# Layer-0 tick tables re-spaced, Vector-engine steps run one tick behind the scan, and the residual-input load moved ahead of its tile

A Trainium2 kernel in raw Bass, reviewed for correctness before it was run.

## The reference

~~~python
import numpy as np
import jax
import jax.numpy as jnp
def _softmax(x, axis=-1):
    return jax.nn.softmax(x, axis=axis)
def _gelu(x):
    return jax.nn.gelu(x, approximate=True)
def _silu(x):
    return jax.nn.silu(x)
def _sigmoid(x):
    return jax.nn.sigmoid(x)
def _layernorm(x, axis=-1, eps=1e-5):
    m = jnp.mean(x, axis=axis, keepdims=True)
    v = jnp.var(x, axis=axis, keepdims=True)
    return (x - m) / jnp.sqrt(v + eps)
def _scatter_add(tgt, idx, src, axis=0):
    return tgt.at[idx].add(src)
def _segment_sum(src, seg, n):
    return jax.ops.segment_sum(src, seg, n)
kernel_name = 'mk_conv_seq_d2_conv_nhwc256_87b617'
def setup_inputs(seed: int = 0):
    np.random.seed(seed)
    _w = jnp.asarray
    def _rec_inputs():
        import jax
        import jax.numpy as jnp
        _gk = jax.random.key(seed)
        x = -0.0002928 + 1 * jax.random.normal(jax.random.fold_in(_gk, 1), (4, 64, 64, 256), jnp.float32)
        return x
    x = _rec_inputs()
    def _L0_conv_setup():
        import jax, jax.numpy as jnp
        import numpy as np
        import math
        DIM = 256
        INNER = 384
        DSTATE = 8
        DTRANK = 48
        WS = 2
        B, H, W = (4, 64, 64)
        EPS = 1e-05
        def _layernorm(x, g, b):
            mu = jnp.mean(x, axis=-1, keepdims=True)
            var = jnp.mean(jnp.square(x - mu), axis=-1, keepdims=True)
            return (x - mu) * jax.lax.rsqrt(var + EPS) * g + b
        def _window_partition(x, ws):
            b, h, w, c = x.shape
            x = x.reshape(b, h // ws, ws, w // ws, ws, c).transpose(0, 1, 3, 2, 4, 5)
            return x.reshape(-1, ws * ws, c)
        def _window_unpartition(x, ws, h, w, b):
            c = x.shape[-1]
            x = x.reshape(b, h // ws, w // ws, ws, ws, c).transpose(0, 1, 3, 2, 4, 5)
            return x.reshape(b, h, w, c)
        def _light_s6(x, xproj_W, dt_W, dt_b, A_log, D):
            proj = x @ xproj_W
            dt_raw = proj[..., :DTRANK]
            b_st = proj[..., DTRANK:DTRANK + DSTATE]
            c_st = proj[..., DTRANK + DSTATE:]
            dt = jax.nn.silu(dt_raw @ dt_W + dt_b)
            a = -jnp.exp(A_log)
            dA = jnp.exp(dt[..., None] * a)
            dBx = dt[..., None] * b_st[:, :, None, :] * x[..., None]
            def step(state, inp):
                dA_t, dBx_t, c_t = inp
                state = dA_t * state + dBx_t
                y = jnp.einsum('bcn,bn->bc', state, c_t)
                return (state, y)
            state0 = jnp.zeros((x.shape[0], x.shape[2], DSTATE), x.dtype)
            _, ys = jax.lax.scan(step, state0, (dA.transpose(1, 0, 2, 3), dBx.transpose(1, 0, 2, 3), c_st.transpose(1, 0, 2)))
            y = ys.transpose(1, 0, 2)
            return y + x * D
        key = jax.random.key(seed)
        ks = jax.random.split(key, 16)
        s = 0.02
        a = jnp.tile(jnp.arange(1, DSTATE + 1, dtype=jnp.float32)[None, :], (INNER, 1))
        A_log = jnp.log(a)
        dt_bias = jnp.full((INNER,), math.log(math.expm1(0.1)), dtype=jnp.float32)
        return {'x': jax.random.normal(ks[0], (B, H, W, DIM), jnp.float32), 'norm_g': jnp.ones((DIM,), jnp.float32), 'norm_b': jnp.zeros((DIM,), jnp.float32), 'in_proj_W': jax.random.normal(ks[1], (DIM, 2 * INNER), jnp.float32) * s, 'fwd_xproj_W': jax.random.normal(ks[2], (INNER, DTRANK + 2 * DSTATE), jnp.float32) * s, 'fwd_dt_W': jax.random.normal(ks[3], (DTRANK, INNER), jnp.float32) * s, 'fwd_dt_b': dt_bias, 'fwd_A_log': A_log, 'fwd_D': jnp.ones((INNER,), jnp.float32), 'bwd_xproj_W': jax.random.normal(ks[4], (INNER, DTRANK + 2 * DSTATE), jnp.float32) * s, 'bwd_dt_W': jax.random.normal(ks[5], (DTRANK, INNER), jnp.float32) * s, 'bwd_dt_b': dt_bias, 'bwd_A_log': A_log, 'bwd_D': jnp.ones((INNER,), jnp.float32), 'dw_kernel': jax.random.normal(ks[6], (3, 3, 1, INNER), jnp.float32) * s, 'pw_W': jax.random.normal(ks[7], (INNER, INNER), jnp.float32) * s, 'gate': jnp.zeros((INNER,), jnp.float32), 'out_W': jax.random.normal(ks[8], (INNER, DIM), jnp.float32) * s, 'norm2_g': jnp.ones((DIM,), jnp.float32), 'norm2_b': jnp.zeros((DIM,), jnp.float32), 'fuse_W1': jax.random.normal(ks[9], (DIM, 2 * DIM), jnp.float32) * s, 'fuse_b1': jnp.zeros((2 * DIM,), jnp.float32), 'fuse_W2': jax.random.normal(ks[10], (2 * DIM, DIM), jnp.float32) * s, 'fuse_b2': jnp.zeros((DIM,), jnp.float32)}
    _L0_conv_all = _L0_conv_setup()
    _L0_conv_in = {k: v for k, v in _L0_conv_all.items() if k in ('norm_g', 'norm_b', 'in_proj_W', 'fwd_xproj_W', 'fwd_dt_W', 'fwd_dt_b', 'fwd_A_log', 'fwd_D', 'bwd_xproj_W', 'bwd_dt_W', 'bwd_dt_b', 'bwd_A_log', 'bwd_D', 'dw_kernel', 'pw_W', 'gate', 'out_W', 'norm2_g', 'norm2_b', 'fuse_W1', 'fuse_b1', 'fuse_W2', 'fuse_b2', )}
    del _L0_conv_all
    def _L1_conv_setup():
        import jax, jax.numpy as jnp
        import numpy as np
        B, H, W, C = (8, 64, 64, 256)
        CK = C // 8
        key = jax.random.key(seed)
        ks = jax.random.split(key, 10)
        s = lambda fan_in: 1.0 / np.sqrt(fan_in)
        return {'x': jax.random.normal(ks[0], (B, H, W, C), dtype=jnp.float32), 'Wf': jax.random.normal(ks[1], (C, CK), dtype=jnp.float32) * s(C), 'bf': jnp.zeros((CK,), dtype=jnp.float32), 'Wg': jax.random.normal(ks[2], (C, CK), dtype=jnp.float32) * s(C), 'bg': jnp.zeros((CK,), dtype=jnp.float32), 'Wh': jax.random.normal(ks[3], (C, C), dtype=jnp.float32) * s(C), 'bh': jnp.zeros((C,), dtype=jnp.float32), 'Wo': jax.random.normal(ks[4], (C, C), dtype=jnp.float32) * s(C), 'bo': jnp.zeros((C,), dtype=jnp.float32), 'gamma': jax.random.normal(ks[5], (1,), dtype=jnp.float32)}
    _L1_conv_all = _L1_conv_setup()
    _L1_conv_in = {k: v for k, v in _L1_conv_all.items() if k in ('Wf', 'bf', 'Wg', 'bg', 'Wh', 'bh', 'Wo', 'bo', 'gamma', )}
    del _L1_conv_all
    return {
        "x": x,
        "L0_conv_norm_g": _L0_conv_in["norm_g"],
        "L0_conv_norm_b": _L0_conv_in["norm_b"],
        "L0_conv_in_proj_W": _L0_conv_in["in_proj_W"],
        "L0_conv_fwd_xproj_W": _L0_conv_in["fwd_xproj_W"],
        "L0_conv_fwd_dt_W": _L0_conv_in["fwd_dt_W"],
        "L0_conv_fwd_dt_b": _L0_conv_in["fwd_dt_b"],
        "L0_conv_fwd_A_log": _L0_conv_in["fwd_A_log"],
        "L0_conv_fwd_D": _L0_conv_in["fwd_D"],
        "L0_conv_bwd_xproj_W": _L0_conv_in["bwd_xproj_W"],
        "L0_conv_bwd_dt_W": _L0_conv_in["bwd_dt_W"],
        "L0_conv_bwd_dt_b": _L0_conv_in["bwd_dt_b"],
        "L0_conv_bwd_A_log": _L0_conv_in["bwd_A_log"],
        "L0_conv_bwd_D": _L0_conv_in["bwd_D"],
        "L0_conv_dw_kernel": _L0_conv_in["dw_kernel"],
        "L0_conv_pw_W": _L0_conv_in["pw_W"],
        "L0_conv_gate": _L0_conv_in["gate"],
        "L0_conv_out_W": _L0_conv_in["out_W"],
        "L0_conv_norm2_g": _L0_conv_in["norm2_g"],
        "L0_conv_norm2_b": _L0_conv_in["norm2_b"],
        "L0_conv_fuse_W1": _L0_conv_in["fuse_W1"],
        "L0_conv_fuse_b1": _L0_conv_in["fuse_b1"],
        "L0_conv_fuse_W2": _L0_conv_in["fuse_W2"],
        "L0_conv_fuse_b2": _L0_conv_in["fuse_b2"],
        "L1_conv_Wf": _L1_conv_in["Wf"],
        "L1_conv_bf": _L1_conv_in["bf"],
        "L1_conv_Wg": _L1_conv_in["Wg"],
        "L1_conv_bg": _L1_conv_in["bg"],
        "L1_conv_Wh": _L1_conv_in["Wh"],
        "L1_conv_bh": _L1_conv_in["bh"],
        "L1_conv_Wo": _L1_conv_in["Wo"],
        "L1_conv_bo": _L1_conv_in["bo"],
        "L1_conv_gamma": _L1_conv_in["gamma"],
    }
def reference(x, L0_conv_norm_g, L0_conv_norm_b, L0_conv_in_proj_W, L0_conv_fwd_xproj_W, L0_conv_fwd_dt_W, L0_conv_fwd_dt_b, L0_conv_fwd_A_log, L0_conv_fwd_D, L0_conv_bwd_xproj_W, L0_conv_bwd_dt_W, L0_conv_bwd_dt_b, L0_conv_bwd_A_log, L0_conv_bwd_D, L0_conv_dw_kernel, L0_conv_pw_W, L0_conv_gate, L0_conv_out_W, L0_conv_norm2_g, L0_conv_norm2_b, L0_conv_fuse_W1, L0_conv_fuse_b1, L0_conv_fuse_W2, L0_conv_fuse_b2, L1_conv_Wf, L1_conv_bf, L1_conv_Wg, L1_conv_bg, L1_conv_Wh, L1_conv_bh, L1_conv_Wo, L1_conv_bo, L1_conv_gamma):
    import jax
    import jax.numpy as jnp
    def _L0_conv_ref(x, norm_g, norm_b, in_proj_W, fwd_xproj_W, fwd_dt_W, fwd_dt_b, fwd_A_log, fwd_D, bwd_xproj_W, bwd_dt_W, bwd_dt_b, bwd_A_log, bwd_D, dw_kernel, pw_W, gate, out_W, norm2_g, norm2_b, fuse_W1, fuse_b1, fuse_W2, fuse_b2):
        import jax, jax.numpy as jnp
        import numpy as np
        import math
        DIM = 256
        INNER = 384
        DSTATE = 8
        DTRANK = 48
        WS = 2
        B, H, W = (4, 64, 64)
        EPS = 1e-05
        def _layernorm(x, g, b):
            mu = jnp.mean(x, axis=-1, keepdims=True)
            var = jnp.mean(jnp.square(x - mu), axis=-1, keepdims=True)
            return (x - mu) * jax.lax.rsqrt(var + EPS) * g + b
        def _window_partition(x, ws):
            b, h, w, c = x.shape
            x = x.reshape(b, h // ws, ws, w // ws, ws, c).transpose(0, 1, 3, 2, 4, 5)
            return x.reshape(-1, ws * ws, c)
        def _window_unpartition(x, ws, h, w, b):
            c = x.shape[-1]
            x = x.reshape(b, h // ws, w // ws, ws, ws, c).transpose(0, 1, 3, 2, 4, 5)
            return x.reshape(b, h, w, c)
        def _light_s6(x, xproj_W, dt_W, dt_b, A_log, D):
            proj = x @ xproj_W
            dt_raw = proj[..., :DTRANK]
            b_st = proj[..., DTRANK:DTRANK + DSTATE]
            c_st = proj[..., DTRANK + DSTATE:]
            dt = jax.nn.silu(dt_raw @ dt_W + dt_b)
            a = -jnp.exp(A_log)
            dA = jnp.exp(dt[..., None] * a)
            dBx = dt[..., None] * b_st[:, :, None, :] * x[..., None]
            def step(state, inp):
                dA_t, dBx_t, c_t = inp
                state = dA_t * state + dBx_t
                y = jnp.einsum('bcn,bn->bc', state, c_t)
                return (state, y)
            state0 = jnp.zeros((x.shape[0], x.shape[2], DSTATE), x.dtype)
            _, ys = jax.lax.scan(step, state0, (dA.transpose(1, 0, 2, 3), dBx.transpose(1, 0, 2, 3), c_st.transpose(1, 0, 2)))
            y = ys.transpose(1, 0, 2)
            return y + x * D
        b, h, w, _ = x.shape
        shortcut = x
        x_norm = _layernorm(x, norm_g, norm_b)
        xz = x_norm @ in_proj_W
        x_proj, z = (xz[..., :INNER], xz[..., INNER:])
        windows = _window_partition(x_proj, WS)
        y_fwd = _light_s6(windows, fwd_xproj_W, fwd_dt_W, fwd_dt_b, fwd_A_log, fwd_D)
        y_bwd = jnp.flip(_light_s6(jnp.flip(windows, 1), bwd_xproj_W, bwd_dt_W, bwd_dt_b, bwd_A_log, bwd_D), 1)
        y_ssm = _window_unpartition(0.5 * (y_fwd + y_bwd), WS, h, w, b)
        y_dw = jax.lax.conv_general_dilated(x_proj, dw_kernel, window_strides=(1, 1), padding='SAME', feature_group_count=INNER, dimension_numbers=('NHWC', 'HWIO', 'NHWC'))
        y_conv = jax.nn.gelu(y_dw @ pw_W, approximate=False)
        alpha = jax.nn.sigmoid(gate)
        y = alpha * y_ssm + (1.0 - alpha) * y_conv
        y = y * jax.nn.silu(z) @ out_W
        x_out = shortcut + y
        h2 = _layernorm(x_out, norm2_g, norm2_b)
        fuse = jax.nn.gelu(h2 @ fuse_W1 + fuse_b1, approximate=False) @ fuse_W2 + fuse_b2
        return x_out + fuse
    def _L1_conv_ref(x, Wf, bf, Wg, bg, Wh, bh, Wo, bo, gamma):
        import jax, jax.numpy as jnp
        import numpy as np
        B, H, W, C = (8, 64, 64, 256)
        CK = C // 8
        b, h, w, c = x.shape
        n = h * w
        xf = x.reshape(b, n, c)
        f = xf @ Wf + bf
        g = xf @ Wg + bg
        hh = xf @ Wh + bh
        scores = jnp.einsum('bnd,bmd->bnm', g, f)
        attn = jax.nn.softmax(scores, axis=-1)
        o = jnp.einsum('bnm,bmc->bnc', attn, hh)
        o = o @ Wo + bo
        out = gamma * o + xf
        return out.reshape(b, h, w, c)
    def _gn(v, G=32, eps=1e-5):
        B_, H_, W_, C_ = v.shape
        g = v.reshape(B_, H_, W_, G, C_ // G)
        m = jnp.mean(g, axis=(1, 2, 4), keepdims=True)
        s = jnp.var(g, axis=(1, 2, 4), keepdims=True)
        return ((g - m) / jnp.sqrt(s + eps)).reshape(v.shape)
    def _ln_c(v, eps=1e-6):
        m = jnp.mean(v, axis=-1, keepdims=True)
        s = jnp.var(v, axis=-1, keepdims=True)
        return (v - m) / jnp.sqrt(s + eps)
    def _ln_t(v, eps=1e-5):
        m = jnp.mean(v, axis=-1, keepdims=True)
        s = jnp.var(v, axis=-1, keepdims=True)
        return (v - m) / jnp.sqrt(s + eps)
    def _to_tokens(v):
        B_, H_, W_, C_ = v.shape
        return v.reshape(B_, H_ * W_, C_)
    def _from_tokens(t, like):
        return t.reshape(like.shape)
    x = _L0_conv_ref(x, L0_conv_norm_g, L0_conv_norm_b, L0_conv_in_proj_W, L0_conv_fwd_xproj_W, L0_conv_fwd_dt_W, L0_conv_fwd_dt_b, L0_conv_fwd_A_log, L0_conv_fwd_D, L0_conv_bwd_xproj_W, L0_conv_bwd_dt_W, L0_conv_bwd_dt_b, L0_conv_bwd_A_log, L0_conv_bwd_D, L0_conv_dw_kernel, L0_conv_pw_W, L0_conv_gate, L0_conv_out_W, L0_conv_norm2_g, L0_conv_norm2_b, L0_conv_fuse_W1, L0_conv_fuse_b1, L0_conv_fuse_W2, L0_conv_fuse_b2)
    x = _L1_conv_ref(x, L1_conv_Wf, L1_conv_bf, L1_conv_Wg, L1_conv_bg, L1_conv_Wh, L1_conv_bh, L1_conv_Wo, L1_conv_bo, L1_conv_gamma)
    return x
_drawn_inputs = setup_inputs
def setup_inputs(seed=0):
    import zlib
    import numpy as np
    out = dict(_drawn_inputs(seed))
    spreads = {'L0_conv_norm_g': (1.0, 0.2),
     'L0_conv_norm_b': (0.0, 0.1),
     'L0_conv_fwd_dt_b': (-2.2521684169769287, 0.2),
     'L0_conv_fwd_D': (1.0, 0.2),
     'L0_conv_bwd_dt_b': (-2.2521684169769287, 0.2),
     'L0_conv_bwd_D': (1.0, 0.2),
     'L0_conv_gate': (0.0, 0.1),
     'L0_conv_norm2_g': (1.0, 0.2),
     'L0_conv_norm2_b': (0.0, 0.1),
     'L0_conv_fuse_b1': (0.0, 0.1),
     'L0_conv_fuse_b2': (0.0, 0.1),
     'L1_conv_bf': (0.0, 0.1),
     'L1_conv_bg': (0.0, 0.1),
     'L1_conv_bh': (0.0, 0.1),
     'L1_conv_bo': (0.0, 0.1)}
    factors = {}
    for name, (base, spread) in spreads.items():
        noise = np.random.default_rng([zlib.crc32(name.encode()), seed]).standard_normal(out[name].shape)
        drawn = base * np.exp(spread * noise) if base else spread * noise
        out[name] = jnp.asarray(drawn.astype(out[name].dtype))
    for name, factor in factors.items():
        out[name] = (out[name] * factor).astype(out[name].dtype)
    return out
~~~

## The kernel before

This version passed the check below.

Parts that the change does not touch are left out, as marked.

~~~python
from contextlib import ExitStack
import concourse.bass as bass
from concourse import mybir
ALU = mybir.AluOpType
ACT = mybir.ActivationFunctionType
AX = mybir.AxisListType
F32 = mybir.dt.float32
F32R = mybir.dt.float32r
P = 128
B, H, W, C = 4, 64, 64, 256
INNER = 384
STATES = 8
RANK = 48
CK = C // 8
EPS = 1e-5
KB = C // P
CB = INNER // P
TOK = 512
TILES = B * H * W // TOK
PER_IMAGE = H * W // TOK
ROWS = TOK // W
T = 4
SPLIT = 3 * CK
TICKS = 48
OWN = {
    0: ["dtb0"], 1: ["dtb1"], 2: ["dtb2"], 3: ["z0"], 4: ["z1"], 5: ["z2"],
    8: ["conv0a"], 9: ["conv0b"], 11: ["conv0c"], 12: ["utb0", "utb1"], 13: ["utb2", "utb3"],
    14: ["conv1a"], 15: ["conv1b"], 17: ["conv1c"], 20: ["conv2a"], 21: ["conv2b"], 22: ["conv2c"],
    26: ["pw0"], 28: ["pw1"], 30: ["pw2"],
}
NEXT = {
    8: ["ln1_stats"], 9: ["ln1_mean"], 12: ["ln1_std"], 14: ["ln1_rstd"], 15: ["ln1_shift"], 16: ["ln1_norm"],
    19: ["xnt0", "xnt1", "xnth"], 23: ["proj"], 24: ["bct"], 25: ["gd_mul"], 26: ["gd_sum"],
    31: ["inx0"], 32: ["inx1"], 33: ["inx2", "inx3"], 34: ["inx4"], 35: ["inx5"],
    36: ["dtf0"], 37: ["dtf1"], 38: ["dtf2"], 42: ["utf0"], 43: ["utf1"], 44: ["utf2"], 45: ["utf3"],
}
BACK = {
    0: ["yt0"], 1: ["yt1"], 2: ["yt2"], 6: ["out0"], 7: ["out1"], 10: ["ln2_stats"], 11: ["ln2_mean"],
    12: ["ln2_std"], 13: ["ln2_rstd"], 14: ["ln2_shift"], 15: ["ln2_norm"], 16: ["h2t0"], 18: ["h2t1"],
    24: ["w10"], 25: ["w11"], 27: ["w12"], 29: ["w13"], 34: ["w20"], 37: ["w21"],
    39: ["x1t0"], 40: ["x1t1"], 42: ["fg0"], 44: ["v0"], 46: ["v1"],
}
DECAYS_AT = [0, 6, 12, 18, 24, 31, 36, 42]
def steps_in_order(*tables):
    return [s for tick in range(TICKS) for table in tables for s in table.get(tick, [])]
NOT_PSUM = ("ln1", "ln2", "gd")
def psum_jobs(*tables):
    return [s.removesuffix("c") for s in steps_in_order(*tables)
            if not s.startswith(NOT_PSUM) and not (s.startswith("conv") and s[-1] in "ab")]
NEXT_JOBS, OWN_JOBS, FRONT_JOBS = psum_jobs(NEXT), psum_jobs(OWN), psum_jobs(OWN, NEXT)
BACK_JOBS = psum_jobs(BACK)
FRONT_BANKS, BACK_BANKS, DECAY_BANKS = 3, 2, 3
BY_DVE = ("yt", "out", "w2", "v")
SPLIT_JOBS = 3
PAIR_OPS = [["p1a"], ["p1b", "s1a"], ["s1b", "p2a", "y1a"], ["p2b", "s2a", "y1b"], ["p3a", "s2b", "y2a"],
            ["p3b", "y3a", "y2b", "y3b"]]
PAIR_LIST = [op for tick in PAIR_OPS for op in tick]
PAIRS = STATES // 2
FIRST_OPS = 2
DIR_OPS = PAIRS * len(PAIR_LIST) + FIRST_OPS
TILE_OPS = 2 * DIR_OPS
FILLS = 6
def exact(k):
    return isinstance(k, int)
def iteration_of(tile, step):
    return tile - 1 if step in NEXT_JOBS else tile
def jobs_of(it):
    if exact(it) and it == -1:
        return NEXT_JOBS
    return OWN_JOBS if exact(it) and it == TILES - 1 else FRONT_JOBS
def jobs_before(it):
    return 0 if exact(it) and it == -1 else len(FRONT_JOBS) * it + len(NEXT_JOBS)
def front_job(tile, step):
    it = iteration_of(tile, step)
    return jobs_before(it) + jobs_of(it).index(step) + 1
def front_bank(tile, step):
    return jobs_of(iteration_of(tile, step)).index(step) % FRONT_BANKS
def bank_user_before(tile, step):
    it = iteration_of(tile, step)
    at = jobs_of(it).index(step)
    if at >= FRONT_BANKS:
        return jobs_before(it) + at - FRONT_BANKS + 1, jobs_of(it)[at - FRONT_BANKS]
    if exact(it) and it == -1:
        return None, None
    jobs = jobs_of(it - 1) if exact(it) else FRONT_JOBS
    last = max(j for j in range(len(jobs)) if j % FRONT_BANKS == at)
    return jobs_before(it) - len(jobs) + last + 1, jobs[last]
def back_job(g, step):
    return len(BACK_JOBS) * g + BACK_JOBS.index(step) + 1
def emptied(g, step):
    dve = step.startswith(BY_DVE)
    same = [s for s in BACK_JOBS if s.startswith(BY_DVE) == dve]
    return dve, len(same) * g + same.index(step) + 1
def state_op(k, d, pair, op):
    at = PAIR_LIST.index(op) + 1
    if pair > 0:
        at += FIRST_OPS
    else:
        at += (PAIR_LIST.index(op) >= 1) + (PAIR_LIST.index(op) >= 3)
    return TILE_OPS * k + DIR_OPS * d + pair * len(PAIR_LIST) + at
def token_of(d, j):
    return j if d == 0 else T - 1 - j
def layer0(nc, keep, x, w, f_d, g_d, v_d, xres_d):
    ctx = ExitStack()
    with ctx:
        def sb(name, shape, dt=F32):
            return ctx.enter_context(nc.sbuf_tensor(name, shape, dt))
        def sem(name):
            return ctx.enter_context(nc.semaphore(name))
# ... lines 110 to 136 left out
        eps = sb("eps", [P, 1])
        edge = sb("edge", [P, 2 * TILES])
        b2_bc = sb("b2_bc", [P, C])
        res_bc = keep["res_bc"]
# ... lines 141 to 162 left out
        conv_sb = y_ch
        xb = sb("xb", [P, T, C])
        stats2 = sb("stats2", [P, T, 6])
        mv2 = sb("mv2", [P, T, 2])
# ... lines 167 to 175 left out
        psF = [ctx.enter_context(nc.psum_tensor(f"psF{i}", [P, 512], F32)) for i in range(FRONT_BANKS)]
        psB = [ctx.enter_context(nc.psum_tensor(f"psB{i}", [P, 512], F32)) for i in range(BACK_BANKS)]
        psD = [ctx.enter_context(nc.psum_tensor(f"psD{i}", [P, 512], F32)) for i in range(DECAY_BANKS)]
        prepare(nc, w, locals())
        x_tok = x.rearrange("b (j wr dr) (wc dc) c -> (b j) dr dc wr wc c", wr=ROWS // 2, dr=2, dc=2)
        x_row = x.rearrange("b h w c -> (b h) w c")
        x_loaded = sem("x_loaded")
# ... lines 183 to 196 left out
        y_half = sem("y_half")
        xb_loaded = sem("xb_loaded")
        stats2_ok = sem("stats2_ok")
        std2_ok = sem("std2_ok")
        bias2_ok = sem("bias2_ok")
        back_full = sem("back_full")
        back_dve = sem("back_dve")
        back_act = sem("back_act")
        fg_high = sem("fg_high")
        fg_ok = sem("fg_ok")
        v_high = sem("v_high")
        fg_stored = sem("fg_stored")
        v_stored = sem("v_stored")
        res_stored = sem("res_stored")
        apart = sem("apart")
        def ticks(k, part):
            for tick in range(TICKS):
                todo = []
                if part in ("all", "tail", "noback"):
                    todo += [(s, k, "own") for s in OWN.get(tick, [])]
                if part in ("all", "front", "noback"):
                    todo += [(s, k + 1, "next") for s in NEXT.get(tick, [])]
                if part in ("all", "tail", "back"):
                    todo += [(s, k - 1, "back") for s in BACK.get(tick, [])]
                yield tick, todo
        def iterations(eng, body, after=2):
            body(-1, 1, "front")
            body(0, 0, "noback")
            body(1, 1, "all")
            with eng.Fori(0, (TILES - 2 - after) // 2) as j:
                body(2 * j + 2, 0, "all")
                body(2 * j + 3, 1, "all")
            for k in range(TILES - after, TILES - 1):
                body(k, k % 2, "all")
            body(TILES - 1, 1, "tail")
            body(TILES, 0, "back")
        block = ctx.enter_context(nc.Block())
        @block.sync
        def _(sp):
            def load_front(f):
                for t in range(T):
                    sp.dma_start(xf[:, t, :], x_tok[f, t // 2, t % 2]).then_inc(x_loaded, 16)
                above = 0 if exact(f) and f == 0 else ROWS * f - 1
                below = B * H - 1 if exact(f) and f == TILES - 1 else ROWS * f + ROWS
                sp.dma_start(xf[0:W, T, :], x_row[above]).then_inc(x_loaded, 16)
                sp.dma_start(xf[W:P, T, :], x_row[below]).then_inc(x_loaded, 16)
            load_front(0)
            def body(k, par, part):
                g = k - 1
                if part in ("all", "tail", "back"):
                    if not exact(g) or g > 0:
                        sp.wait_ge(res_stored, 16 * g)
                        sp.wait_ge(back_full, back_job(g - 1, "x1t1"))
                    for t in range(T):
                        sp.dma_start(xb[:, t, :], x_tok[g, t // 2, t % 2]).then_inc(xb_loaded, 16)
                if part in ("all", "front", "noback") and not (exact(k) and k + 2 > TILES - 1):
                    sp.wait_ge(front_full, front_job(k + 1, "xnth"))
                    load_front(k + 2)
                if part in ("all", "tail", "back"):
                    sp.wait_ge(back_dve, emptied(g, "w21")[1])
                    sp.dma_start(xres_d[g], xb[:, :, :]).then_inc(res_stored, 16)
                    sp.wait_ge(fg_ok, g + 1)
                    for dst, r0, parts in ((f_d, 0, (fg_hi, fg_hi, fg_lo)), (g_d, CK, (fg_hi, fg_lo, fg_hi))):
                        for i, src in enumerate(parts):
                            sp.dma_start(dst[g, i * CK:(i + 1) * CK, :],
                                         src[r0:r0 + CK, :].bitcast(F32)).then_inc(fg_stored, 16)
                    for i in range(2):
                        sp.wait_ge(back_dve, emptied(g, f"v{i}")[1])
                        sp.dma_start(v_d[g, :, 2 * i:2 * i + 2, :], v_st[:, i, :, :].bitcast(F32)).then_inc(v_stored, 16)
            iterations(sp, body, after=4)
            sp.wait_ge(res_stored, 16 * TILES)
            sp.wait_ge(fg_stored, 96 * TILES)
            sp.wait_ge(v_stored, 32 * TILES)
        @block.tensor
        def _(pe):
            def turn(out, in_):
                return pe.transpose(out, in_, ident[:, :])
            def front(step, f, par):
                if step.startswith(NOT_PSUM):
                    return
                kind, i = (step, "") if step in ("proj", "bct", "xnth") else (step[:-1], step[-1])
                job = step
                if step.startswith("conv"):
                    kind, i = "conv", step[4]
                    job = "conv" + i
                bank = psF[front_bank(f, job)]
                n, user = bank_user_before(f, job)
                if n is not None and not (kind == "conv" and step[-1] != "a"):
                    pe.wait_ge(front_out, n)
                    if user.startswith("xnt"):
                        pe.wait_ge(split_ok, SPLIT_JOBS * (iteration_of(f, job) + 2))
                if kind == "xnt":
                    if i == "0":
                        pe.wait_ge(stats1_ok, 5 * f + 5)
                    for t in range(T):
                        mm = turn(bank[:, t * P:(t + 1) * P], xf[:, t, int(i) * P:int(i) * P + P])
                elif kind == "xnth":
                    for kb in range(KB):
                        mm = turn(bank[:, kb * P:(kb + 1) * P], xf[:, T, kb * P:(kb + 1) * P])
                elif kind in ("inx", "z", "proj"):
                    if kind == "inx":
                        cb, dr = int(i) // 2, int(i) % 2
                        outs, src = bank[:, 0:TOK // 2 + W], [x[:, :, dr, :] for x in xnt]
                        wts = [x[:, :, cb * P:(cb + 1) * P] for x in in_w]
                    else:
                        outs = bank[:, :].rearrange("p (h n) -> p h n", h=2)
                        src = [x[:, :, :, 0:TOK // 2] for x in xnt]
                        c0 = INNER + int(i or 0) * P
                        wts = xproj_w if kind == "proj" else [x[:, :, c0:c0 + P] for x in in_w]
                    if kind == "proj":
                        pe.wait_ge(split_ok, SPLIT_JOBS * (f + 1))
                    for n, (a, b) in enumerate(((0, 0), (0, 1), (1, 0))):
                        for kb in range(KB):
                            mm = pe.matmul(outs, wts[a][:, kb, :], src[b][:, kb],
                                           start=n == 0 and kb == 0, stop=n == 2 and kb == KB - 1)
                elif kind == "bct":
                    pe.wait_ge(front_out, front_job(f, "proj"))
                    for t in range(T):
                        mm = turn(bank[:, t * P:(t + 1) * P], proj_sb[:, t * P:(t + 1) * P])
# ... lines 316 to 345 left out
                mm.then_inc(front_full, 1)
            def back(step, g, par):
                if step.startswith(NOT_PSUM):
                    return
# ... lines 350 to 352 left out
                if at >= BACK_BANKS:
                    dve, n = emptied(g, BACK_JOBS[at - BACK_BANKS])
                    pe.wait_ge(back_dve if dve else back_act, n)
                elif not (exact(g) and g == 0):
                    last = max(j for j in range(len(BACK_JOBS)) if j % BACK_BANKS == at % BACK_BANKS)
                    dve, n = emptied(g - 1, BACK_JOBS[last])
                    pe.wait_ge(back_dve if dve else back_act, n)
# ... lines 360 to 364 left out
                elif kind == "out":
                    if i == 0:
                        pe.wait_ge(back_dve, emptied(g, "yt2")[1])
                    for t in range(2):
                        for cb in range(CB):
# ... lines 370 to 377 left out
                elif kind == "w1":
                    if i == 0:
                        pe.wait_ge(back_act, emptied(g, "h2t1")[1])
                    for kb in range(KB):
                        mm = pe.matmul(bank[:, :], w1[:, kb, i * P:(i + 1) * P], xt[:, kb, :],
                                       start=kb == 0, stop=kb == KB - 1)
                elif kind == "w2":
                    if i == 0:
                        pe.wait_ge(back_act, emptied(g, "w13")[1])
                    for t in range(2):
                        for fb in range(2 * KB):
# ... lines 389 to 391 left out
                elif kind == "x1t":
                    if i == 0:
                        pe.wait_ge(back_dve, emptied(g, "w21")[1])
                    for t in range(T):
                        mm = turn(bank[:, t * P:(t + 1) * P], xb[:, t, i * P:(i + 1) * P])
                elif kind == "fg":
                    if i == 0:
                        pe.wait_ge(back_act, emptied(g, "x1t1")[1])
                    for kb in range(KB):
                        mm = pe.matmul(bank[0:2 * CK, :], fg_w[:, kb, :], xt[:, kb, :],
                                       start=kb == 0, stop=kb == KB - 1)
                elif kind == "v":
                    for t in range(2):
                        for kb in range(KB):
                            t4 = 2 * i + t
                            mm = pe.matmul(bank[:, t * C:(t + 1) * C], xt[:, kb, t4 * P:(t4 + 1) * P],
                                           value_w[:, kb, :], start=kb == 0, stop=kb == KB - 1)
                mm.then_inc(back_full, 1)
            def turn_decays(k, par, pair8, j):
                d, pair, n = pair8 // PAIRS, pair8 % PAIRS, j % 2
# ... lines 412 to 417 left out
                elif pair8 > 0:
                    b8 = pair8 - 1
                    pe.wait_ge(state_ok, state_op(k, b8 // PAIRS, b8 % PAIRS, ops[j - DECAY_BANKS]))
                elif not (exact(k) and k == 0):
                    pe.wait_ge(state_ok, state_op(k - 1, 1, PAIRS - 1, ops[j - DECAY_BANKS]))
                slot = step if d == 0 else 2 - step
                for cb in range(CB):
                    mm = turn(psD[j % DECAY_BANKS][:, cb * P:(cb + 1) * P], dec[:, pair8 % 2, n, cb, slot, :])
                mm.then_inc(dec_full, 1)
            def body(k, par, part):
                for tick, todo in ticks(k, part):
                    if part not in ("front", "back"):
                        turn_decays(k, par, tick // 6, tick % 6)
                    for step, tile, where in todo:
                        if where == "back":
                            back(step, tile, 1 - par)
                        else:
                            front(step, tile, 1 - par if where == "next" else par)
            iterations(pe, body)
        @block.scalar
        def _(act):
            def front(step, f, par):
# ... lines 440 to 503 left out
                last.then_inc(front_out, 1)
            def back(step, g, par):
                if step == "ln2_std":
                    act.wait_ge(stats2_ok, 5 * g + 2)
# ... lines 508 to 512 left out
                i = int(step[-1])
                act.wait_ge(back_full, back_job(g, step))
                if step.startswith("h2t"):
                    nc.scalar.activation(xt[:, i, :], bank[:, :], ACT.Identity, scale=col[:, g2_c[i]:g2_c[i] + 1],
# ... lines 517 to 534 left out
            def decays(k, pair8):
# ... lines 536 to 542 left out
                for n in range(2):
                    for cb in range(CB):
                        nc.scalar.activation(dec[:, pair8 % 2, n, cb, :, :],
                                             dt[:, d, cb, first * P:(first + 3) * P].rearrange("p (t w) -> p t w", t=3),
                                             ACT.Exp, scale=decay[:, cb, d, 2 * pair + n:2 * pair + n + 1]
                                             ).then_inc(dec_ok, 1)
            def body(k, par, part):
                for tick, todo in ticks(k, part):
                    if tick in DECAYS_AT and part != "back":
# ... lines 552 to 561 left out
        def _(pool):
            def multiply(f, step):
# ... lines 564 to 567 left out
                elif not (exact(f) and f == 0):
                    pool.wait_ge(front_full, front_job(f - 1, "utb3"))
                if d == 0 and cb == 0:
                    pool.wait_ge(front_out, front_job(f, "inx5"))
                for dr in range(2):
                    src = xp[:, cb, 1 + dr:dr + ROWS:2, 1:W + 1].rearrange("p wr (wc dc) -> p dc wr wc", dc=2)
# ... lines 574 to 578 left out
                last.then_inc(u_mul, 1)
            def body(k, par, part):
                for tick, todo in ticks(k, part):
                    for step, tile, where in todo:
                        if step.startswith("dt"):
                            multiply(tile, step)
                        elif step == "ln2_norm":
                            pool.wait_ge(stats2_ok, 5 * tile + 5)
                            for t in range(T):
                                last = nc.gpsimd.tensor_tensor(xb[:, t, :], xb[:, t, :], b2_bc[:, :], ALU.add)
                            last.then_inc(bias2_ok, 1)
            iterations(pool, body)
        @block.vector
        def _(dve):
            def norm_step(what, tile, x_in, out, n, stats, mv, std, shift, ok, std_ok):
                base = 5 * tile
                if what == "stats":
                    for i in range(n):
# ... lines 597 to 602 left out
                elif what == "rstd":
                    dve.wait_ge(std_ok, tile + 1)
                    last = nc.vector.reciprocal(std[:, :, :], std[:, :, :])
                elif what == "shift":
# ... lines 607 to 615 left out
            def front(step, f, par):
                if step.startswith("ln1") and step != "ln1_std":
                    if step == "ln1_stats":
                        dve.wait_ge(x_loaded, 96 * (f + 1))
                        if not (exact(f) and f == 0):
                            dve.wait_ge(front_out, front_job(f - 1, "inx5"))
                        for s in range(2):
                            last = nc.vector.tensor_scalar(halo_bias[:, s, :], in_bias[:, 0:CB],
# ... lines 624 to 626 left out
                elif step.startswith("xnt"):
                    bank = psF[front_bank(f, step)]
                    dve.wait_ge(front_out, front_job(f, step))
                    if step == "xnth":
                        src, at = bank[:, 0:KB * P].rearrange("p (kb h n) -> p kb h n", kb=KB, h=2), slice(TOK // 2, None)
                        hi, lo = (x[:, :, :, at] for x in xnt)
# ... lines 633 to 635 left out
                    nc.vector.tensor_tensor(lo, src, hi.bitcast(F32), ALU.subtract).then_inc(split_ok, 1)
                elif step == "gd_mul":
                    dve.wait_ge(front_out, front_job(f, "bct"))
                    nc.vector.tensor_tensor(bcm[:, par, :, :, :], bc[:, par, 0:T:T - 1, :, 0:STATES],
                                            bc[:, par, 0:T:T - 1, :, STATES:2 * STATES], ALU.mult).then_inc(direct_ok, 1)
                elif step == "gd_sum":
                    dve.wait_ge(direct_ok, 2 * f + 1)
                    nc.vector.tensor_reduce(direct[:, par, :, :, :], bcm[:, par, :, :, :], AX.X,
                                            ALU.add).then_inc(direct_ok, 1)
                elif step.startswith("pw"):
# ... lines 646 to 648 left out
                    nc.vector.scalar_tensor_tensor(r_sb[:, cb, :], gel[:, cb % 2, :], mix[:, 1, cb:cb + 1],
                                                   r_sb[:, cb, :], ALU.mult, ALU.add).then_inc(r_ok, 1)
            def back(step, g, par):
                if step.startswith("ln2"):
                    if step != "ln2_std":
                        if step == "ln2_stats":
                            dve.wait_ge(back_dve, emptied(g, "out1")[1])
                        norm_step(step[4:], g, xb, h2, T, stats2, mv2, std2, shift2, stats2_ok, std2_ok)
                    return
                if not step.startswith(("yt", "out", "w2", "v", "fg")):
                    return
                bank = psB[BACK_JOBS.index(step) % BACK_BANKS]
                i = int(step[-1])
                if step == "fg0":
                    dve.wait_ge(fg_high, g + 1)
                    nc.vector.tensor_tensor(fg_lo[0:2 * CK, :], fg_raw[0:2 * CK, :], fg_hi[0:2 * CK, :].bitcast(F32),
                                            ALU.subtract).then_inc(fg_ok, 1)
                    return
                if step.startswith("v"):
# ... lines 668 to 670 left out
                    return
                dve.wait_ge(back_full, back_job(g, step))
                if step.startswith("yt"):
                    if i == 0:
# ... lines 675 to 680 left out
                else:
                    half = xb[:, 2 * i:2 * i + 2, :].rearrange("p t c -> p (t c)")
                    if step == "out0":
                        dve.wait_ge(xb_loaded, 16 * T * (g + 1))
                    elif step == "w20":
                        dve.wait_ge(bias2_ok, g + 1)
                    nc.vector.tensor_tensor(half, bank[:, :], half, ALU.add).then_inc(back_dve, 1)
            def states(k, par, pair8, j):
# ... lines 689 to 710 left out
                for op in PAIR_OPS[j]:
                    step, n = int(op[1]), "ab".index(op[2])
                    p_t, s_t = p_st[:, n, :], s_st[:, n, :]
                    if op[0] == "p":
                        fill = FILLS * (2 * PAIRS * k + pair8) + j + 1
                        if pair == 0 and op == "p1a":
                            dve.wait_ge(front_out, front_job(k, f"ut{'fb'[d]}3"))
                            if d == 0:
                                dve.wait_ge(direct_ok, 2 * k + 2)
                                if not (exact(k) and k < 2):
                                    dve.wait_ge(back_full, back_job(k - 2, "yt2"))
                        if step > 1:
                            done(f"s{step - 1}{op[2]}")
                        elif pair8 > 0:
                            b8 = pair8 - 1
                            dve.wait_ge(state_ok, state_op(k, b8 // PAIRS, b8 % PAIRS, f"y3{op[2]}"))
                        elif not (exact(k) and k == 0):
                            dve.wait_ge(state_ok, state_op(k - 1, 1, PAIRS - 1, f"y3{op[2]}"))
                        dve.wait_ge(dec_full, fill)
                        dec_ps = psD[j % DECAY_BANKS][:, 0:INNER]
                        if step == 1:
                            nc.vector.scalar_tensor_tensor(p_t, u[:, d, token_of(d, 0), :], scalar(0, n, "b"), dec_ps,
                                                           ALU.mult, ALU.mult).then_inc(state_ok, 1)
                        else:
                            nc.vector.tensor_tensor(p_t, s_t, dec_ps, ALU.mult).then_inc(state_ok, 1)
                    elif op[0] == "s":
                        done(f"p{step}{op[2]}" if step == 1 else f"y1{op[2]}")
                        nc.vector.scalar_tensor_tensor(s_t, u[:, d, token_of(d, step), :], scalar(step, n, "b"), p_t,
                                                       ALU.mult, ALU.add).then_inc(state_ok, 1)
                    else:
                        y_t = y_tok[:, par, token_of(d, step), :]
                        src = s_t if step < 3 else p_t
                        done(f"s{step}{op[2]}" if step < 3 else f"p3{op[2]}")
                        if op[2] == "a" and pair == 0 and d == 0 and step < 3:
                            nc.vector.tensor_scalar(y_t, src, scalar(step, n, "c"), None, ALU.mult).then_inc(state_ok, 1)
                        else:
                            y_before(op)
                            nc.vector.scalar_tensor_tensor(y_t, src, scalar(step, n, "c"), y_t,
                                                           ALU.mult, ALU.add).then_inc(state_ok, 1)
                    if pair == 0 and op == "p1a":
                        if d == 1:
                            dve.wait_ge(state_ok, state_op(k, 0, PAIRS - 1, "y3b"))
                        direct_term(0)
                    if pair == 0 and op == "s1a":
                        direct_term(1)
            def body(k, par, part):
                for tick, todo in ticks(k, part):
                    if part not in ("front", "back"):
                        states(k, par, tick // 6, tick % 6)
                    for step, tile, where in todo:
                        if where == "back":
                            back(step, tile, 1 - par)
                        else:
                            front(step, tile, 1 - par if where == "next" else par)
            iterations(dve, body)
def prepare(nc, w, m):
    ctx = ExitStack()
    with ctx:
        def sem(name):
            return ctx.enter_context(nc.semaphore(name))
        wh, wo, wh_t = (m["hid"][:, i, :].rearrange("p (b c) -> p b c", b=KB) for i in range(3))
        bh_rep = m["hid"][:, 3, 0:KB * P].rearrange("p (b c) -> p b c", b=KB)
        bo_bc = m["hid"][:, 3, KB * P:KB * P + C]
        a_log = m["y_ch"][:, 0, 0:CB * 2 * STATES].rearrange("p (cb d n) -> p cb d n", cb=CB, d=2)
        in_raw = m["r_sb"][:, :, :].rearrange("p cb n -> p (cb n)").rearrange("p (kb n) -> p kb n", kb=KB)
        in_g = m["q_sb"][:, :, :].rearrange("p cb n -> p (cb n)").rearrange("p (kb n) -> p kb n", kb=KB)
        in_gt = m["ut"][:, :, 0:KB * P]
        xproj_raw = m["xt"][:, 0, 0:CB * P].rearrange("p (cb n) -> p cb n", cb=CB)
        xproj_g = m["xt"][:, 1, 0:KB * P].rearrange("p (kb n) -> p kb n", kb=KB)
        col, mix = m["col"], m["mix"]
        ident, ones = m["ident"], m["ones"]
        ps, psB, psD = m["psF"], m["psB"], m["psD"]
        loaded = sem("loaded")
        built = sem("built")
        act_ok = sem("act_ok")
        dve_ok = sem("dve_ok")
        pe_ok = sem("pe_ok")
        split_done, split_done_dve = sem("split_done"), sem("split_done_dve")
        def channels(v):
            return v.rearrange("(b p) -> p b", p=P)
        def rows(v):
            return v.rearrange("(b p) n -> p b n", p=P)
        loads = [
            (in_raw, rows(w["in_proj_W"])),
            (m["pw_w"][:, :, :], rows(w["pw_W"])), (m["out_w"][:, :, :], rows(w["out_W"])),
            (m["w1"][:, :, :], rows(w["fuse_W1"])), (m["w2"][:, :, :], rows(w["fuse_W2"])),
            (xproj_raw[:, :, 0:64], rows(w["fwd_xproj_W"])), (xproj_raw[:, :, 64:128], rows(w["bwd_xproj_W"])),
            (m["dt_w"][0:RANK, :], w["fwd_dt_W"]), (m["dt_w"][64:64 + RANK, :], w["bwd_dt_W"]),
            (wh[:, :, :], rows(w["Wh"])), (wo[:, :, :], rows(w["Wo"])),
            (m["b2_bc"][:, :], w["fuse_b2"].partition_broadcast(P)), (bo_bc, w["bo"].partition_broadcast(P)),
            (m["gamma_sb"][:, :], w["gamma"].partition_broadcast(P)),
        ]
        for i, (weight, bias) in enumerate((("Wf", "bf"), ("Wg", "bg"))):
            loads.append((m["fg_w"][:, :, i * CK:(i + 1) * CK], rows(w[weight])))
            loads.append((m["fg_bias"][i * CK:(i + 1) * CK, 0:1], w[bias].rearrange("(p o) -> p o", o=1)))
        vectors = []
        for c, v in ((m["g1_c"], w["norm_g"]), (m["b1_c"], w["norm_b"]), (m["g2_c"], w["norm2_g"]),
                     (m["b2_c"], w["norm2_b"]), (m["dtb_c"][0], w["fwd_dt_b"]), (m["dtb_c"][1], w["bwd_dt_b"]),
                     (m["df_c"], w["fwd_D"]), (m["db_c"], w["bwd_D"]), (m["gate_c"], w["gate"]),
                     (m["fb1_c"], w["fuse_b1"]), (m["bh_c"], w["bh"])):
            vectors.append((col[:, c[0]:c[-1] + 1], channels(v)))
        for d, v in enumerate((w["fwd_A_log"], w["bwd_A_log"])):
            loads.append((a_log[:, :, d, :], rows(v)))
        dw = w["dw_kernel"].rearrange("kh kw o (cb p) -> cb p (kh kw o)", p=P)
        for cb in range(CB):
            vectors.append((m["taps"][:, cb, :], dw[cb]))
        n_loads = len(loads) + len(vectors)
        with nc.Block() as block:
            @block.sync
# ... lines 820 to 826 left out
            def _(pool):
# ... lines 828 to 833 left out
                nc.gpsimd.affine_select(out=ident[:, :], in_=ident[:, :], compare_op=ALU.not_equal, fill=1.0,
                                        base=0, pattern=[[-1, P]], channel_multiplier=1).then_inc(built, 1)
                nc.gpsimd.memset(m["edge"][:, 0:2 * TILES:2 * PER_IMAGE], 0.0)
                nc.gpsimd.memset(m["edge"][:, 2 * PER_IMAGE - 1:2 * TILES:2 * PER_IMAGE], 0.0).then_inc(built, 1)
            @block.scalar
            def _(act):
# ... lines 840 to 928 left out
KEYS = PER_IMAGE * T
QT = TOK // P
MAX_STEPS = 28
MAX_AT = {}
for _r in range(KEYS):
    MAX_AT.setdefault(_r * MAX_STEPS // KEYS, []).append(_r)
MAX_REDUCE, MAX_DIAGONAL, MAX_SPREAD, MAX_ROWS = MAX_STEPS, MAX_STEPS + 1, MAX_STEPS + 2, MAX_STEPS + 3
def layer1(nc, keep, f_d, g_d, v_d, xres_d, out):
    ctx = ExitStack()
    with ctx:
        def sb(name, shape, dt=F32):
            return ctx.enter_context(nc.sbuf_tensor(name, shape, dt))
        def ps(name):
            return ctx.enter_context(nc.psum_tensor(name, [P, 512], F32))
        def sem(name):
            return ctx.enter_context(nc.semaphore(name))
# ... lines 945 to 989 left out
        def _(pool):
            for i, (part, value) in enumerate((
# ... lines 992 to 994 left out
                if i:
                    pool.wait_ge(const_ok, i)
                nc.gpsimd.memset(part, value).then_inc(const_ok, 1)
            def body(c, par, img, half):
                pool.wait_ge(res_loaded[par], 16 * (half + 1))
# ... lines 1000 to 1004 left out
        def _(sp):
# ... lines 1006 to 1009 left out
            def load_keys_values(img, j):
                sp.dma_start(f_st[0:SPLIT, j, :].bitcast(F32), f_d[img * PER_IMAGE + j]).then_inc(kv_loaded[j], 16)
                for part, dst in ((slice(0, C), vh[:, T * j:T * j + T, 0:C]), (slice(C, 2 * C), vl[:, T * j:T * j + T, :])):
                    sp.dma_start(dst.bitcast(F32), v_d[img * PER_IMAGE + j, :, :, part]).then_inc(kv_loaded[j], 16)
            def load_queries(c, par):
                sp.dma_start(gq[par][0:SPLIT, :].bitcast(F32), g_d[c]).then_inc(g_loaded, 16)
# ... lines 1016 to 1192 left out
def build(nc, x, w, out):
    f_d = nc.dram_tensor("keys_d", [TILES, SPLIT, TOK], F32, kind="Internal").ap()
    g_d = nc.dram_tensor("queries_d", [TILES, SPLIT, TOK], F32, kind="Internal").ap()
    v_d = nc.dram_tensor("values_d", [TILES, P, T, 2 * C], F32, kind="Internal").ap()
    xres_d = nc.dram_tensor("residual_d", [TILES, P, T, C], F32, kind="Internal").ap()
    with ExitStack() as ctx:
        keep = {
            "ident": ctx.enter_context(nc.sbuf_tensor("ident", [P, P], F32)),
            "ones": ctx.enter_context(nc.sbuf_tensor("ones", [P, P], F32)),
            "gamma": ctx.enter_context(nc.sbuf_tensor("gamma_sb", [P, 1], F32)),
            "res_bc": ctx.enter_context(nc.sbuf_tensor("res_bc", [P, C], F32)),
# ... lines 1204 to 1210 left out
def kernel(**inputs):
# ... lines 1212 to 1218 left out
    for short, name in names.items():
        a = _np.ascontiguousarray(inputs[name])
        arrays[f"in_{name}_dram"] = a
        args[short] = nc.dram_tensor(f"in_{name}_dram", a.shape, _mybir.dt.from_np(a.dtype), kind="ExternalInput").ap()
    out = nc.dram_tensor("out_0_dram", (B, H, W, C), F32, kind="ExternalOutput").ap()
# ... lines 1224 to 1227 left out
~~~

## The change

The change smooths the layer-0 software pipeline. Front and back steps are spread more evenly over the 48 ticks, and the Vector engine issues each tick's non-scan steps one tick late, so that it does not stall on PSUM results that the Tensor engine has only just started. The sync queue loads `xb` for tile 0 up front. It loads each later tile's `xb` as soon as the previous residual is stored and transposed, instead of at the start of the iteration that needs it.

~~~diff
--- before.py
+++ after.py
@@ -22,24 +22,24 @@
 T = 4
 SPLIT = 3 * CK
 TICKS = 48
 OWN = {
-    0: ["dtb0"], 1: ["dtb1"], 2: ["dtb2"], 3: ["z0"], 4: ["z1"], 5: ["z2"],
-    8: ["conv0a"], 9: ["conv0b"], 11: ["conv0c"], 12: ["utb0", "utb1"], 13: ["utb2", "utb3"],
-    14: ["conv1a"], 15: ["conv1b"], 17: ["conv1c"], 20: ["conv2a"], 21: ["conv2b"], 22: ["conv2c"],
-    26: ["pw0"], 28: ["pw1"], 30: ["pw2"],
+    0: ["dtb0"], 1: ["dtb1"], 2: ["dtb2"], 4: ["z0"], 5: ["z1"], 6: ["z2"],
+    9: ["conv0a"], 10: ["conv0b"], 11: ["conv0c"], 12: ["utb0", "utb1"], 13: ["utb2", "utb3"],
+    14: ["conv1a"], 15: ["conv1b"], 16: ["conv1c"], 18: ["conv2a"], 19: ["conv2b"], 20: ["conv2c"],
+    25: ["pw0"], 27: ["pw1"], 29: ["pw2"],
 }
 NEXT = {
-    8: ["ln1_stats"], 9: ["ln1_mean"], 12: ["ln1_std"], 14: ["ln1_rstd"], 15: ["ln1_shift"], 16: ["ln1_norm"],
-    19: ["xnt0", "xnt1", "xnth"], 23: ["proj"], 24: ["bct"], 25: ["gd_mul"], 26: ["gd_sum"],
-    31: ["inx0"], 32: ["inx1"], 33: ["inx2", "inx3"], 34: ["inx4"], 35: ["inx5"],
+    9: ["ln1_stats"], 10: ["ln1_mean"], 12: ["ln1_std"], 14: ["ln1_rstd"], 16: ["ln1_shift"], 17: ["ln1_norm"],
+    21: ["xnt0"], 22: ["xnt1"], 23: ["xnth"], 26: ["proj"], 28: ["bct"], 29: ["gd_mul"], 31: ["gd_sum"],
+    30: ["inx0"], 31: ["inx1"], 32: ["inx2"], 33: ["inx3"], 34: ["inx4"], 35: ["inx5"],
     36: ["dtf0"], 37: ["dtf1"], 38: ["dtf2"], 42: ["utf0"], 43: ["utf1"], 44: ["utf2"], 45: ["utf3"],
 }
 BACK = {
-    0: ["yt0"], 1: ["yt1"], 2: ["yt2"], 6: ["out0"], 7: ["out1"], 10: ["ln2_stats"], 11: ["ln2_mean"],
-    12: ["ln2_std"], 13: ["ln2_rstd"], 14: ["ln2_shift"], 15: ["ln2_norm"], 16: ["h2t0"], 18: ["h2t1"],
-    24: ["w10"], 25: ["w11"], 27: ["w12"], 29: ["w13"], 34: ["w20"], 37: ["w21"],
-    39: ["x1t0"], 40: ["x1t1"], 42: ["fg0"], 44: ["v0"], 46: ["v1"],
+    1: ["yt0"], 2: ["yt1"], 3: ["yt2"], 7: ["out0"], 8: ["out1"], 10: ["ln2_stats"], 11: ["ln2_mean"],
+    12: ["ln2_std"], 13: ["ln2_rstd"], 14: ["ln2_shift"], 15: ["ln2_norm"], 17: ["h2t0"], 18: ["h2t1"],
+    22: ["w10"], 23: ["w11"], 24: ["w12"], 26: ["w13"], 32: ["w20"], 34: ["w21"],
+    38: ["x1t0"], 39: ["x1t1"], 41: ["fg0"], 43: ["v0"], 45: ["v1"],
 }
 DECAYS_AT = [0, 6, 12, 18, 24, 31, 36, 42]
 def steps_in_order(*tables):
     return [s for tick in range(TICKS) for table in tables for s in table.get(tick, [])]
@@ -48,8 +48,9 @@
     return [s.removesuffix("c") for s in steps_in_order(*tables)
             if not s.startswith(NOT_PSUM) and not (s.startswith("conv") and s[-1] in "ab")]
 NEXT_JOBS, OWN_JOBS, FRONT_JOBS = psum_jobs(NEXT), psum_jobs(OWN), psum_jobs(OWN, NEXT)
 BACK_JOBS = psum_jobs(BACK)
+LAG = 1
 FRONT_BANKS, BACK_BANKS, DECAY_BANKS = 3, 2, 3
 BY_DVE = ("yt", "out", "w2", "v")
 SPLIT_JOBS = 3
 PAIR_OPS = [["p1a"], ["p1b", "s1a"], ["s1b", "p2a", "y1a"], ["p2b", "s2a", "y1b"], ["p3a", "s2b", "y2a"],
@@ -239,17 +240,15 @@
                 above = 0 if exact(f) and f == 0 else ROWS * f - 1
                 below = B * H - 1 if exact(f) and f == TILES - 1 else ROWS * f + ROWS
                 sp.dma_start(xf[0:W, T, :], x_row[above]).then_inc(x_loaded, 16)
                 sp.dma_start(xf[W:P, T, :], x_row[below]).then_inc(x_loaded, 16)
+            def load_back(g):
+                for t in range(T):
+                    sp.dma_start(xb[:, t, :], x_tok[g, t // 2, t % 2]).then_inc(xb_loaded, 16)
             load_front(0)
+            load_back(0)
             def body(k, par, part):
                 g = k - 1
-                if part in ("all", "tail", "back"):
-                    if not exact(g) or g > 0:
-                        sp.wait_ge(res_stored, 16 * g)
-                        sp.wait_ge(back_full, back_job(g - 1, "x1t1"))
-                    for t in range(T):
-                        sp.dma_start(xb[:, t, :], x_tok[g, t // 2, t % 2]).then_inc(xb_loaded, 16)
                 if part in ("all", "front", "noback") and not (exact(k) and k + 2 > TILES - 1):
                     sp.wait_ge(front_full, front_job(k + 1, "xnth"))
                     load_front(k + 2)
                 if part in ("all", "tail", "back"):
@@ -259,8 +258,12 @@
                     for dst, r0, parts in ((f_d, 0, (fg_hi, fg_hi, fg_lo)), (g_d, CK, (fg_hi, fg_lo, fg_hi))):
                         for i, src in enumerate(parts):
                             sp.dma_start(dst[g, i * CK:(i + 1) * CK, :],
                                          src[r0:r0 + CK, :].bitcast(F32)).then_inc(fg_stored, 16)
+                    if not exact(g) or g < TILES - 1:
+                        sp.wait_ge(res_stored, 16 * (g + 1))
+                        sp.wait_ge(back_full, back_job(g, "x1t1"))
+                        load_back(g + 1)
                     for i in range(2):
                         sp.wait_ge(back_dve, emptied(g, f"v{i}")[1])
                         sp.dma_start(v_d[g, :, 2 * i:2 * i + 2, :], v_st[:, i, :, :].bitcast(F32)).then_inc(v_stored, 16)
             iterations(sp, body, after=4)
@@ -753,12 +756,17 @@
                         direct_term(0)
                     if pair == 0 and op == "s1a":
                         direct_term(1)
             def body(k, par, part):
+                late = []
                 for tick, todo in ticks(k, part):
                     if part not in ("front", "back"):
                         states(k, par, tick // 6, tick % 6)
-                    for step, tile, where in todo:
+                    late.append(todo)
+                    due = [late.pop(0)] if len(late) > LAG else []
+                    if tick == TICKS - 1:
+                        due += late
+                    for step, tile, where in sum(due, []):
                         if where == "back":
                             back(step, tile, 1 - par)
                         else:
                             front(step, tile, 1 - par if where == "next" else par)
~~~

## The check

The check is the build for the chip, then a run in the instruction-level simulator with its race detector on. The run must end, and the outputs must be finite and agree with the reference within bounds. The ways it can end:

A. it passes
B. a data race: two accesses to the same memory (SBUF, PSUM or DRAM) that nothing orders, a PSUM bank conflict among them
C. a semaphore race: a wait that different increments can meet, or an increment or clear that is not ordered with a wait and can change what the wait sees
D. deadlock or hang: instructions wait on each other for ever, whether the build finds the cycle, the simulator stops, or the run times out
E. NaN or inf turns up in an output or on the way
F. wrong values: finite, but they differ from the reference by more than the check allows
G. a read of memory that was never written or still holds another tile's data, or an access out of bounds
H. the build refuses the kernel: no space, an operand or instruction that the hardware rules do not allow, or a check of the builder such as low-precision accumulation
I. the chip stops the program with an error

## The review, before the run

**Job counts and banks.** All PSUM counts derive from the tables. `OWN_JOBS` (16), `NEXT_JOBS` (18) and `BACK_JOBS` (18) keep their order. `FRONT_JOBS` still has 34 entries, but conv2 now precedes xnt0, and the run after xnth is pw0, proj, pw1, bct, pw2.
- The new indices are conv2 12, xnt0 13, xnt1 14, xnth 15, pw0 16, proj 17, pw1 18.
- pw0, proj and pw1 therefore inherit the three xnt banks. Each takes the `user.startswith("xnt")` wait of `3 * (it + 2)`, which is exactly the count after tile it+1's splits.
- In iteration -1, proj, bct and inx0 inherit those banks and wait for 3.
- Each convolution holds its bank from part a to part c (ticks 9–11, 14–16, 18–20). No other psF job falls inside those spans.

**Deadlock from the lag.** The Vector engine now runs `states(t)` and then the steps of tick t-1. `states(t)` needs `turn_decays(t)`, which follows the Tensor engine's steps up to t-1. A Tensor step at tick p may therefore wait only on a Vector step at tick p-1 or earlier.
- Tensor waits on Vector steps: yt2 (3) on yt0 (1), out0 (7) on yt2 (3), h2t0 (17) on ln2_norm (15), xnt0 (21) on ln1_norm (17).
- Also pw0 (25) and proj (26) on xnth (23), x1t0 (38) on w21 (34), and the next yt0 and yt1 on v0 (43) and v1 (45). All satisfy the rule.
- Scalar engine: ln2_std (12) waits for ln2_mean (11), which runs after `states(12)`. That state's decays cannot come from a later Scalar step. ln1_std (12) waits on tick 10.
- `turn_decays(t)` waits for `states(t-3)`, which needs only Vector steps up to t-5.

**Flush.** At tick 47 `late` holds two lists, and both run through `due += late`. `late` is rebuilt per body, so no step crosses an iteration or the `Fori` edge. Step order on the engine is unchanged, so the counts of `back_dve`, `direct_ok`, `split_ok` and `stats*_ok` hold.

**xb reuse.** `load_back(g + 1)` follows `res_stored >= 16 * (g + 1)` and `back_full` for x1t1(g). The store is the last DMA reader and x1t1 the last Tensor reader. x1t0 already waited for w21, which waited for the Pool bias add, which waited for the ln2 reads.
- The load is now issued before the v stores, which read only `v_st`.
- Loads: tile 0 in the prologue, tiles 1–31 from g = 0–30, none at g = 31. That gives 32 × 64 increments against the out0 wait `16 * T * (g + 1)`.
- At most one generation of `xb` loads is in flight, so `xb_loaded` is unambiguous.
- The prologue load starts in the same place as `load_front(0)`, after `prepare`'s block.

**Other buffers.**
- `conv_sb = y_ch`: out0 and out1 (7, 8) still precede conv0 on the Tensor queue, and out0 waits for yt2.
- `xnt`: z2 (6) precedes xnt0 (21).
- `xt`: w13 (26) precedes x1t0 (38).
- `proj_sb`: the dtb reads precede the next proj.
- `bc`: bct (28) follows `turn_decays(28)`, so the states of tile k-1 are long finished.
- `xp`: conv2 (20) and utb3 (13) precede inx0 (30).

**Least trusted place.** The lag weakens implicit ordering through `turn_decays`. pw0 and pw2 share `gel[:, 0]`. Formerly pw2 (30) followed `states(27)`, after pw0's Vector read. Now pw2 (29) follows only `states(26)`, before that read. Safety then needs an explicit Scalar wait on `r_ok`, in lines not shown. The per-step `then_inc(r_ok, 1)` makes one likely. The z writes against the yt reads already needed an explicit wait in the old schedule.

**Numerics, shapes, space.** Arithmetic, operands and allocations do not change. The eight PSUM banks stay split 3 + 2 + 3.

Chances: A 83%, B 7%, C 1%, D 5%, E 1%, F 1%, G 1%, H 1%, I 0%.

Forecast: A.

## The result

The version deadlocked.

~~~text
DeadlockException: Deadlock detected!
simulate(): machine quiescent with 17 timeline(s) still parked — deadlock:
  core 0 I-249: parked on SemWait { wait: SyncWait { sync_type: semaphore, id: 110, ant_name: Some("front_full"), wait_mode: sem_ge_imm, wait_value: Some(34), wait_reg: None }, receive_overhead_ns: 0 }
  core 0 I-4551: parked on SemWait { wait: SyncWait { sync_type: semaphore, id: 110, ant_name: Some("front_full"), wait_mode: sem_ge_imm, wait_value: Some(22), wait_reg: None }, receive_overhead_ns: 8 }
  core 0 I-4552: parked on DeviceAcquire { device: Engine { engine: Activation, component: WAIT_STAGE }, role: OTHER, parts: DeviceParts { mask: 65535, mode: 0 } }
  core 0 I-4553: parked on DeviceAcquire { device: Engine { engine: Activation, component: WAIT_STAGE }, role: OTHER, parts: DeviceParts { mask: 65535, mode: 0 } }
  core 0 I-4555: parked on DeviceAcquire { device: Engine { engine: Activation, component: WAIT_STAGE }, role: OTHER, parts: DeviceParts { mask: 65535, mode: 0 } }
  core 0 I-4556: parked on DeviceAcquire { device: Engine { engine: Activation, component: WAIT_STAGE }, role: OTHER, parts: DeviceParts { mask: 65535, mode: 0 } }
  core 0 I-4557: parked on DeviceAcquire { device: Engine { engine: Activation, component: WAIT_STAGE }, role: OTHER, parts: DeviceParts { mask: 65535, mode: 0 } }
  core 0 I-4559: parked on DeviceAcquire { device: Engine { engine: Activation, component: WAIT_STAGE }, role: OTHER, parts: DeviceParts { mask: 65535, mode: 0 } }
  core 0 I-6022: parked on SemWait { wait: SyncWait { sync_type: semaphore, id: 111, ant_name: Some("front_out"), wait_mode: sem_ge_imm, wait_value: Some(46), wait_reg: None }, receive_overhead_ns: 8 }
  core 0 I-6277: parked on SemWait { wait: SyncWait { sync_type: semaphore, id: 115, ant_name: Some("direct_ok"), wait_mode: sem_ge_imm, wait_value: Some(2), wait_reg: None }, receive_overhead_ns: 11 }
  core 0 I-745: parked on DeviceAcquire { device: Engine { engine: PE, component: WAIT_STAGE }, role: OTHER, parts: DeviceParts { mask: 65535, mode: 0 } }
  core 0 I-745: parked on SemWait { wait: SyncWait { sync_type: semaphore, id: 121, ant_name: Some("state_ok"), wait_mode: sem_ge_imm, wait_value: Some(1), wait_reg: None }, receive_overhead_ns: 29 }
  core 0 I-746: parked on DeviceAcquire { device: Engine { engine: PE, component: WAIT_STAGE }, role: OTHER, parts: DeviceParts { mask: 65535, mode: 0 } }
  core 0 I-747: parked on DeviceAcquire { device: Engine { engine: PE, component: WAIT_STAGE }, role: OTHER, parts: DeviceParts { mask: 65535, mode: 0 } }
[cut]
~~~

## The repair

A later version passed the same check. Against the failing version:

~~~diff
--- before.py
+++ after.py
@@ -24,20 +24,20 @@
 TICKS = 48
 OWN = {
     0: ["dtb0"], 1: ["dtb1"], 2: ["dtb2"], 4: ["z0"], 5: ["z1"], 6: ["z2"],
     9: ["conv0a"], 10: ["conv0b"], 11: ["conv0c"], 12: ["utb0", "utb1"], 13: ["utb2", "utb3"],
     14: ["conv1a"], 15: ["conv1b"], 16: ["conv1c"], 18: ["conv2a"], 19: ["conv2b"], 20: ["conv2c"],
     25: ["pw0"], 27: ["pw1"], 29: ["pw2"],
 }
 NEXT = {
     9: ["ln1_stats"], 10: ["ln1_mean"], 12: ["ln1_std"], 14: ["ln1_rstd"], 16: ["ln1_shift"], 17: ["ln1_norm"],
-    21: ["xnt0"], 22: ["xnt1"], 23: ["xnth"], 26: ["proj"], 28: ["bct"], 29: ["gd_mul"], 31: ["gd_sum"],
-    30: ["inx0"], 31: ["inx1"], 32: ["inx2"], 33: ["inx3"], 34: ["inx4"], 35: ["inx5"],
+    21: ["xnt0"], 22: ["xnt1"], 23: ["xnth"], 26: ["proj"], 28: ["bct"], 29: ["gd_mul"],
+    30: ["inx0"], 31: ["gd_sum", "inx1"], 32: ["inx2"], 33: ["inx3"], 34: ["inx4"], 35: ["inx5"],
     36: ["dtf0"], 37: ["dtf1"], 38: ["dtf2"], 42: ["utf0"], 43: ["utf1"], 44: ["utf2"], 45: ["utf3"],
 }
 BACK = {
     1: ["yt0"], 2: ["yt1"], 3: ["yt2"], 7: ["out0"], 8: ["out1"], 10: ["ln2_stats"], 11: ["ln2_mean"],
     12: ["ln2_std"], 13: ["ln2_rstd"], 14: ["ln2_shift"], 15: ["ln2_norm"], 17: ["h2t0"], 18: ["h2t1"],
     22: ["w10"], 23: ["w11"], 24: ["w12"], 26: ["w13"], 32: ["w20"], 34: ["w21"],
     38: ["x1t0"], 39: ["x1t1"], 41: ["fg0"], 43: ["v0"], 45: ["v1"],
 }
 DECAYS_AT = [0, 6, 12, 18, 24, 31, 36, 42]
~~~

## Why

**The fault.** The edited `NEXT` literal names tick 31 twice:

~~~python
    21: ["xnt0"], 22: ["xnt1"], 23: ["xnth"], 26: ["proj"], 28: ["bct"], 29: ["gd_mul"], 31: ["gd_sum"],
    30: ["inx0"], 31: ["inx1"], 32: ["inx2"], 33: ["inx3"], 34: ["inx4"], 35: ["inx5"],
~~~

A Python dict literal keeps the last value given for a repeated key. `NEXT[31]` is therefore `["inx1"]`, and `gd_sum` is in no table. `ticks()` never yields it, so the branch `elif step == "gd_sum":` never runs. Python reports no error. The job lists do not change either, because `NOT_PSUM` filters out every step that starts with `gd`.

**The arithmetic.** Each tile should raise `direct_ok` twice, once in `gd_mul` and once in `gd_sum`. The consumer uses a fixed formula, `dve.wait_ge(direct_ok, 2 * k + 2)`.

In Vector order, `body(-1, 1, "front")` comes first. Its tick-29 `gd_mul` for tile 0 raises `direct_ok` to 1. Then comes `body(0, 0, "noback")`, whose tick 0 calls `states`, and op `p1a` waits for 2. The next increment in the shown code is `gd_mul` for tile 1. It belongs to tick 29 of that same body, and the lag runs it in tick 30, so it stands behind the parked wait on the same engine. The count stays at 1. This is the message `direct_ok`, `wait_value: Some(2)`. It cannot be `gd_sum`'s own wait, because `2 * f + 1` is odd.

**The other parked waits follow.**
- Tensor parks on `state_ok`, value 1. `state_op(0, 0, 0, "p1a")` is 1, and `p1a` is the blocked operation. The wait line in `turn_decays` is left out, but the value fits the reuse of `psD[0]` at tick 3.
- `front_full` is then 18 + 3 = 21, after dtb0 to dtb2. Scalar waits for 22, which is z0 of tile 0 at tick 4.
- Sync waits for 34. `front_job(1, "xnth")` is 18 + 15 + 1 = 34.
- The `front_out` wait for 46 equals `front_job(1, "dtf0")`, 18 + 27 + 1. That fits the Pool multiply, whose wait line is left out.

**The repair.** It removes `31: ["gd_sum"]` and writes `31: ["gd_sum", "inx1"]`. Both steps now exist at tick 31. `gd_sum` for tile 0 brings `direct_ok` to 2 before `states` asks for it. This restores a missing producer and loosens no wait, so it is a cure. `gd_sum` is also the only writer of `direct` in the shown code, so lowering the wait instead would have left that buffer without its sum.

In the repair's diff, `30: ["inx0"]` is unchanged and still starts its line. The PSUM job order is the same before and after.

The rest of the change stays in the version that passed: `LAG`, `late`, `load_back` and the other new ticks. The passing run therefore clears them of this deadlock.

**Not settled.** The message is cut, and not all of the 17 timelines are printed.

## On a chip

A chip would hang too, because the instruction stream holds a wait for 2 on a semaphore that reaches only 1. The Trainium skill's page "Debugging Trainium Hangs" lists unsatisfiable semaphore waits as a cause of hangs. No chip run is shown.

## The review in hindsight

The step that went wrong is "Step order on the engine is unchanged, so the counts of `back_dve`, `direct_ok`, `split_ok` and `stats*_ok` hold." It assumed that every step printed in the literal is also in the dict. The count taken under "Job counts and banks" covered PSUM jobs only, and `gd_sum` is not one. So `NEXT_JOBS (18)` was right and showed nothing.

The shown code was enough. `31:` stands twice in adjacent lines of `NEXT`. Counting `direct_ok` with numbers would have asked for two producers per tile against `2 * k + 2`, and a lookup of `NEXT[31]` would have found one of them gone.

The lag by itself keeps the order of the steps, but read against the old tables the claim of unchanged order was also false. The old `gd_mul` (25) ran before `pw0` (26), and the new `pw0` (25) runs before `gd_mul` (29).

The deadlock search looked only at the lag and at which tick each producer has, not at whether the producer is issued. The checks of the lag, the flush and the `xb` reuse are consistent with the later pass, which kept all three. The doubt about `gel` drew the least trust, though the pw ticks and the lag are the same in the version that passed.

## What to carry to other kernels

When a schedule is a dict literal keyed by tick and a change moves entries, check the keys for repeats first: the later value silently replaces the earlier one. Compare the set of steps before and after the edit, including steps that derived job lists filter out. For each semaphore whose wait is a fixed formula per tile, count the increments that the tables really issue, because such a wait does not adapt when a step vanishes.
